# A change to a kernel

A Trainium2 kernel in raw Bass. Each change is traced through the code before it is run; then its result is given, and at the end why.

## The inputs

From the reference program:

~~~python
kernel_name = 'mk_gnn_resnorm_d1_gnn_r64_321fbf'
_drawn_inputs = setup_inputs
def setup_inputs(seed: int=0):
    np.random.seed(seed)
    _w = jnp.asarray
    def _rec_inputs():
        import jax
        import jax.numpy as jnp
        _gk = jax.random.key(seed)
        x = -0.000202 + 1 * jax.random.normal(jax.random.fold_in(_gk, 1), (100000, 256), jnp.float32)
        src = jax.random.randint(jax.random.fold_in(_gk, 2), (25000,), 0, 100000, jnp.int32)
        dst = jnp.minimum((100000 * jax.random.uniform(jax.random.fold_in(_gk, 3), (25000,)) ** 2.0).astype(jnp.int32), 99999)
        _o = jnp.argsort(dst, stable=True)
        src = src[_o]
        dst = dst[_o]
        return (x, src, dst)
    x, src, dst = _rec_inputs()
    def _L0_gnn_setup():
        import jax, jax.numpy as jnp
        import numpy as np
        N_NODES = 25000
        N_EDGES = 6250
        D = 256
        key = jax.random.key(seed)
        k1, k2, k3, k4, k5 = jax.random.split(key, 5)
        feat = jax.random.normal(k1, (N_NODES, D), dtype=jnp.float32)
        src = jax.random.randint(k2, (N_EDGES,), 0, N_NODES, dtype=jnp.int32)
        dst = jax.random.randint(k3, (N_EDGES,), 0, N_NODES, dtype=jnp.int32)
        a = float(np.sqrt(6.0 / (D + D)))
        W1 = jax.random.uniform(k4, (D, D), minval=-a, maxval=a, dtype=jnp.float32)
        W2 = jax.random.uniform(k5, (D, D), minval=-a, maxval=a, dtype=jnp.float32)
        b = jnp.zeros((D,), dtype=jnp.float32)
        return {'feat': feat, 'W1': W1, 'W2': W2, 'b': b, 'src': src, 'dst': dst}
    _L0_gnn_all = _L0_gnn_setup()
    _L0_gnn_in = {k: v for k, v in _L0_gnn_all.items() if k in ('W1', 'W2', 'b')}
    del _L0_gnn_all
    return {'x': x, 'src': src, 'dst': dst, 'L0_gnn_W1': _L0_gnn_in['W1'], 'L0_gnn_W2': _L0_gnn_in['W2'], 'L0_gnn_b': _L0_gnn_in['b']}
def setup_inputs(seed=0):
    import zlib
    import numpy as np
    out = dict(_drawn_inputs(seed))
    spreads = {'L0_gnn_b': (0.0, 0.1)}
    factors = {}
    for name, (base, spread) in spreads.items():
        noise = np.random.default_rng([zlib.crc32(name.encode()), seed]).standard_normal(out[name].shape)
        drawn = base * np.exp(spread * noise) if base else spread * noise
        out[name] = jnp.asarray(drawn.astype(out[name].dtype))
    for name, factor in factors.items():
        out[name] = (out[name] * factor).astype(out[name].dtype)
    return out
~~~

## The kernel

This version passes the check below. Parts that the changes do not touch are left out, as marked.

~~~python
def gnn_resnorm(nc, x, src, dst, w1, w2, b, out):
    from contextlib import ExitStack
    import concourse.bass as bass
    from concourse import mybir
    F32, F16, BF16, I32 = mybir.dt.float32, mybir.dt.float16, mybir.dt.bfloat16, mybir.dt.int32
    ALU = mybir.AluOpType
    ACT = mybir.ActivationFunctionType
    P = 128
    N, D = x.shape
    E = src.shape[0]
    KB = D // P
    TE = P - 1
    USED = -(-E // TE)
    PAIRS = -(-USED // 2)
    TILES = 2 * PAIRS
    TOP = P
    REST = TILES - TOP
    E_LAST = E - (USED - 1) * TE
    LO = 2 * P
    HI = -(-N // LO)
    TABLE = LO * HI
    PAD_SRC = TABLE - 1
    PAD_DST = N + N // 2
    SKIP = 1 << 18
    LN_EPS = 1e-5
    SLOPE = 0.01
    assert PAD_SRC >= N and USED == TILES - 1
    R = 8
    ROWS = P * R
    CHUNKS = N // ROWS
    LEFT = N - CHUNKS * ROWS
    RL = 7
    PL = LEFT // RL
    STEPS = CHUNKS + 1
    NX = 8
    AHEAD = 3
    assert PL * RL == LEFT and PL <= P
    HT = 5
    BATCHES = -(-USED // HT)
    HB = 3
    PER_STEP = 3
    LS = -(-BATCHES // PER_STEP)
    LT = 6
    LOOKS = TILES // LT
    NL = 11
    assert LOOKS * LT == TILES and LOOKS % NL == 0
    KP = 25
    K = 2 * KP
    LEAD = KP - 2
    NM, NA, NZ, NS, NK = 3, 2, 3, 4, 3
    LAST = 9
    def batch(k):
        return range(HT * k, min(HT * (k + 1), USED))
    FIRST_PAIR, EVERY, EARLY = STEPS - 18, 2, 10
    order = []
    for c in range(STEPS + 4):
        order.append(("dense", c))
        if c >= FIRST_PAIR and (c - FIRST_PAIR) % EVERY == 0 and (c - FIRST_PAIR) // EVERY < EARLY:
            order.append(("pair", (c - FIRST_PAIR) // EVERY))
    pairs_in = sum(1 for kind, _ in order if kind == "pair")
    order += [("pair", q) for q in range(pairs_in, PAIRS + LAST + 1)]
    x_chunks = x[0:CHUNKS * ROWS, :].rearrange("(c p r) d -> c p (r d)", p=P, r=R)
    o_chunks = out[0:CHUNKS * ROWS, :].rearrange("(c p r) d -> c p (r d)", p=P, r=R)
    x_left = x[CHUNKS * ROWS:N, :].rearrange("(p r) d -> p (r d)", r=RL)
    o_left = out[CHUNKS * ROWS:N, :].rearrange("(p r) d -> p (r d)", r=RL)
    table = nc.dram_tensor("degree_root_table", (TABLE, 1), F32).ap()
    keys = nc.dram_tensor("edge_keys", (TILES * P,), F32).ap()
    ctx = ExitStack()
    with ctx:
        def sb(name, shape, dt=F32, stack=ctx):
            return stack.enter_context(nc.sbuf_tensor(name, shape, dt))
        def pb(name, shape, dt=F32):
            return ctx.enter_context(nc.psum_tensor(name, shape, dt))
        def sem(name):
            return ctx.enter_context(nc.semaphore(name))
        def sems(name, n):
            return [sem(f"{name}{k}") for k in range(n)]
        ident = sb("ident", [P, P])
        w_sb = sb("w_sb", [P, 2, KB, D])
        ones3 = sb("ones3", [3, P], BF16)
        eps = sb("eps", [P, 1])
        cst = sb("cst", [P, 1, D])
        bias3 = sb("bias3", [3, D], BF16)
        cols = sb("cols", [P, 3, TILES])
        tix = sb("tix", [P, TILES, 2], I32)
        rix = sb("rix", [P, TILES, 2], I32)
# ... lines 87 to 89 left out
        xy = sb("xy", [P, NX, R, D])
        bst = sb("bst", [P, 3, R, 6])
        mv = sb("mv", [P, NX, R, 2])
        std = sb("std", [P, NX, R])
        rstd = sb("rstd", [P, NX, R])
        nmr = sb("nmr", [P, NX, R])
        xd = sb("xd", [P, K, D])
        ss = sb("ss", [P, NS, 2])
        nrm = sb("nrm", [P, NS, 2])
        nrc = sb("nrc", [P, NS, 2])
        unit = sb("unit", [P, NS, 2])
        est = sb("est", [P, NS, 2, 6])
# ... lines 102 to 105 left out
        with ExitStack() as shared:
            iota_i = sb("iota_i", [P, HI], I32, stack=shared)
            bb = sb("bb", [P, D], stack=shared)
            csq = sb("csq", [P, D], stack=shared)
            cn = sb("cn", [P, 4], stack=shared)
            split_f = sb("split_f", [1, 2, D], stack=shared)
            split_h = sb("split_h", [1, 3, D], BF16, stack=shared)
            rows_i = sb("rows_i", [P, 3, 2, P], I32, stack=shared)
            rows_f = sb("rows_f", [P, 3, 2, P], stack=shared)
            rows_k = sb("rows_k", [P, 2, P], stack=shared)
            cols_i = sb("cols_i", [P, 2, TILES], I32, stack=shared)
            hilo_i = sb("hilo_i", [P, 2, 2, TILES], I32, stack=shared)
            same = sb("same", [P, TILES], stack=shared)
        xs = sb("xs", [P, K, D])
        with ExitStack() as early:
            iota_h = sb("iota_h", [P, HI], F16, stack=early)
            hilo = sb("hilo", [P, 2, 2, TILES], stack=early)
# ... lines 123 to 128 left out
        match = sb("match", [P, NM, 2, P])
        ab = sb("ab", [P, NA, 2, 2, KB, P])
        xdt = sb("xdt", [P, 2, 2, KB, P])
        z = sb("z", [P, NZ, 2, D])
        ps = [pb(f"ps{k}", [P, 512]) for k in range(8)]
        hist = ps[6:8]
        ps_s, ps_x, ps_e, ps_c, sq = ps[0:2], ps[2:4], ps[4:6], ps[6], ps[7]
        s_zero = sem("s_zero")
        s_xd_zero = sem("s_xd_zero")
        s_look_one = sem("s_look_one")
# ... lines 139 to 148 left out
        s_csq = sem("s_csq")
# ... lines 150 to 153 left out
        s_hist = sem("s_hist")
# ... lines 155 to 158 left out
        s_store = sems("s_store", NX)
        s_added = sem("s_added")
# ... lines 161 to 165 left out
        s_normed = sem("s_normed")
        s_look = sems("s_look", NL)
        s_lkp = sem("s_lkp")
        s_weight = sem("s_weight")
        s_rowsin = sems("s_rowsin", 8)
        s_kr = sems("s_kr", NK)
        s_match = sem("s_match")
        s_csum = sem("s_csum")
        s_carry = sem("s_carry")
        s_turned = sem("s_turned")
        s_xdt = sem("s_xdt")
        s_sums = sem("s_sums")
        s_ab = sem("s_ab")
        s_emb = sem("s_emb")
        s_z = sem("s_z")
        s_leaky = sem("s_leaky")
# ... lines 182 to 185 left out
        s_y = sem("s_y")
# ... lines 187 to 192 left out
        s_scat = sems("s_scat", 4)
        block = ctx.enter_context(nc.Block())
        def parts(c):
            return (PL, RL) if c == CHUNKS else (P, R)
        def is_chunk(c):
            return 0 <= c < STEPS
        def is_pair(q):
            return 0 <= q < PAIRS
        def rows_in(t):
            return s_rowsin[t % 8], 32 * (t // 8 + 1)
        @block.sync
        def _(sp):
            def load(c):
                slot = c % NX
                pc, rc = parts(c)
                if c >= NX:
                    sp.wait_ge(s_store[slot], 16 * (c // NX))
                sp.dma_start(xy[0:pc, slot, 0:rc, :].rearrange("p r d -> p (r d)"),
                             x_left if pc == PL else x_chunks[c]).then_inc(s_load[slot], 16)
            def store(c):
                slot = c % NX
                pc, rc = parts(c)
                sp.wait_ge(s_normed, c + 1)
                sp.dma_start(o_left if pc == PL else o_chunks[c],
                             xy[0:pc, slot, 0:rc, :].rearrange("p r d -> p (r d)")).then_inc(s_store[slot], 16)
            def load_keys(q):
                if q >= NK:
                    sp.wait_ge(s_match, q - NK + 1)
                sp.dma_start(kr[:, q % NK, :, :].rearrange("p t e -> p (t e)"),
                             keys[bass.ds(q * 2 * P, 2 * P)].rearrange("(o e) -> o e", o=1).to_broadcast([P, 2 * P])
                             ).then_inc(s_kr[q % NK], 16)
# ... lines 224 to 226 left out
                def shifted_rows(first, tiles, width):
                    return bass.AP(tensor=vec.tensor, offset=first * TE - 1 + on, ap=[[TE, tiles], [1, width]])
# ... lines 229 to 242 left out
            def dense_step(c):
                if is_chunk(c + AHEAD):
                    load(c + AHEAD)
                if is_chunk(c - 4):
                    store(c - 4)
            def pair_step(q):
                if is_pair(q + NK):
                    load_keys(q + NK)
# ... lines 251 to 261 left out
                    dense_step(n)
                else:
                    pair_step(n)
            store(STEPS - 1) if ("dense", STEPS + 3) not in order else None
            for slot in range(NX):
                sp.wait_ge(s_store[slot], 16 * (-(-(STEPS - slot) // NX)))
        @block.gpsimd
        def _(pool):
# ... lines 270 to 279 left out
            nc.gpsimd.memset(xd[:, :, :], 0.0).then_inc(s_xd_zero, 1)
            last_entry = pool.to_reg(TABLE - 1)
            last_row = pool.to_reg(N - 1)
            def gather(p):
                for t in (2 * p, 2 * p + 1):
                    if t >= 8:
                        pool.wait_ge(s_rowsin[t % 8], 32 * (t // 8))
                    for k, buf in enumerate((xs, xd)):
                        nc.gpsimd.indirect_dma_start(
                            buf[:, t % K, :], None, x,
                            bass.IndirectOffsetOnAxis(ap=rix[:, t, k:k + 1], axis=0),
                            bounds_check=last_row, oob_is_err=False).then_inc(s_rowsin[t % 8], 16)
            def next_gather(p):
                pool.wait_ge(s_sums, p - KP + 1)
                pool.wait_ge(s_scat[p % 4], 32 * ((p - KP) // 4 + 1))
                gather(p)
            def look_up(g):
                if g >= NL:
                    pool.wait_ge(s_look[g % NL], 32 * LT * (g // NL))
                for t in range(LT * g, LT * (g + 1)):
                    for k in range(2):
                        nc.gpsimd.indirect_dma_start(
                            look[:, t, k:k + 1], None, table,
                            bass.IndirectOffsetOnAxis(ap=tix[:, t, k:k + 1], axis=0),
                            bounds_check=last_entry, oob_is_err=False).then_inc(s_look[g % NL], 16)
            def scatter(p):
                pool.wait_ge(s_done, p + 1)
                if p >= 4:
                    pool.wait_ge(s_scat[p % 4], 32 * (p // 4))
                for t in (2 * p, 2 * p + 1):
                    nc.gpsimd.indirect_dma_start(
                        out, bass.IndirectOffsetOnAxis(ap=rix[:, t, 1:2], axis=0), xd[:, t % K, :], None,
                        bounds_check=last_row, oob_is_err=False).then_inc(s_scat[p % 4], 16)
            pool.wait_ge(s_rix, 2)
            pool.wait_ge(s_keys, 32)
            pool.wait_ge(s_bias3, 48)
            nc.gpsimd.memset(xs[0:1, 0, :], 0.0).then_inc(s_xd_zero, 1)
            pool.wait_ge(s_xd_zero, 2)
            for p in range(KP):
                if BATCHES * p // KP >= 3:
                    pool.wait_ge(s_hist, BATCHES * p // KP - 2)
                gather(p)
            pool.wait_ge(s_table, 32)
            for g in range(LOOKS):
                look_up(g)
            for slot in range(NX):
                pool.wait_ge(s_store[slot], 16 * (-(-(STEPS - slot) // NX)))
            for p in range(PAIRS):
                scatter(p)
                if is_pair(p + LEAD) and p + LEAD >= KP:
                    next_gather(p + LEAD)
            for slot in range(4):
                pool.wait_ge(s_scat[slot], 32 * (-(-(PAIRS - slot) // 4)))
        @block.scalar
        def _(act):
            act.wait_ge(s_leakyb, 1)
            nc.scalar.activation(csq[:, :], cst[:, 0, :], ACT.Square, accum_out=cn[:, 0:1]).then_inc(s_csq, 1)
            act.wait_ge(s_csq, 1)
            nc.scalar.activation(cn[:, 1:2], cn[:, 0:1], ACT.Sqrt).then_inc(s_csq, 1)
            def dense_norm(c, first, last):
                slot = c % NX
                pc, rc = parts(c)
                if first == 0:
                    act.wait_ge(s_rstd, c + 1)
                for r in range(first, min(last, rc)):
                    ins = nc.scalar.activation(xy[0:pc, slot, r, :], xy[0:pc, slot, r, :], ACT.Identity,
                                               scale=rstd[0:pc, slot, r:r + 1], bias=nmr[0:pc, slot, r:r + 1])
                if last == R:
                    ins.then_inc(s_normed, 1)
            def dense_std(c):
                slot = c % NX
                pc, rc = parts(c)
                act.wait_ge(s_var, c + 1)
                nc.scalar.activation(std[0:pc, slot, 0:rc], mv[0:pc, slot, 0:rc, 1], ACT.Sqrt,
                                     bias=eps[0:pc, :]).then_inc(s_std, 1)
            def dense_step(c):
                if is_chunk(c - 3):
                    dense_norm(c - 3, 0, R // 2)
                if is_chunk(c - 2):
                    dense_std(c - 2)
                if is_chunk(c - 3):
                    dense_norm(c - 3, R // 2, R)
            def table_root():
                act.wait_ge(s_clip, 1)
                nc.scalar.activation(root[:, :, :], root[:, :, :], ACT.Sqrt).then_inc(s_root, 1)
                act.wait_ge(s_root, 1)
                for m in range(2):
                    act.dma_start(table[m * P * HI:(m + 1) * P * HI, :].rearrange("(l h) o -> l (h o)", h=HI),
                                  root[:, m, :]).then_inc(s_table, 16)
            def carry(t):
                act.wait_ge(s_csum, t + 1)
                act.wait_ge(*rows_in(t + 1))
                nc.scalar.activation(xs[0:1, (t + 1) % K, :], ps_c[0:1, (t % 2) * D:(t % 2 + 1) * D],
                                     ACT.Copy).then_inc(s_carry, 1)
            def copy_turned(q):
                act.wait_ge(s_turned, q + 1)
                if q >= 2:
                    act.wait_ge(s_ab, q - 1)
                nc.scalar.activation(xdt[:, q % 2, :, :, :].rearrange("p h k e -> p (h k e)"), ps_x[q % 2][:, :],
                                     ACT.Copy).then_inc(s_xdt, 1)
            def copy_emb(q):
                act.wait_ge(s_emb, q + 1)
                if q >= NZ:
                    act.wait_ge(s_y, q - NZ + 1)
                nc.scalar.activation(z[:, q % NZ, :, :].rearrange("p h d -> p (h d)"), ps_e[q % 2][:, :],
                                     ACT.Copy).then_inc(s_z, 1)
            def squares(q):
                act.wait_ge(s_leaky, q + 1)
                if q >= NS:
                    act.wait_ge(s_norm, q - NS + 1)
                for h in range(2):
                    if h or q:
                        act.wait_ge(s_sq, 2 * q + h)
                    nc.scalar.activation(sq[:, 0:D], z[:, q % NZ, h, :], ACT.Square,
                                         accum_out=ss[:, q % NS, h:h + 1]).then_inc(s_sq, 1)
            def norms(q):
                act.wait_ge(s_sq, 2 * q + 2)
                if q >= NS:
                    act.wait_ge(s_clamp, q - NS + 1)
                nc.scalar.activation(nrm[:, q % NS, :], ss[:, q % NS, :], ACT.Sqrt).then_inc(s_norm, 1)
            def edge_std(q):
                act.wait_ge(s_evar, q + 1)
                if q >= NS:
                    act.wait_ge(s_ers, q - NS + 1)
                nc.scalar.activation(esd[:, q % NS, :], emv[:, q % NS, :, 1], ACT.Sqrt, bias=eps[:, :]).then_inc(s_esd, 1)
            def edge_norm(q):
                act.wait_ge(s_enm, q + 1)
                for h in range(2):
                    t = (2 * q + h) % K
                    ins = nc.scalar.activation(xd[:, t, :], xd[:, t, :], ACT.Identity,
                                               scale=ers[:, q % NS, h:h + 1], bias=enm[:, q % NS, h:h + 1])
                ins.then_inc(s_done, 1)
            def pair_step(q):
                if is_pair(q - 4):
                    copy_emb(q - 4)
                if is_pair(q):
                    carry(2 * q)
                if is_pair(q - 1):
                    copy_turned(q - 1)
                if is_pair(q - 5):
                    squares(q - 5)
                if is_pair(q - 8):
                    edge_std(q - 8)
                if is_pair(q) and q < PAIRS - 1:
                    carry(2 * q + 1)
                if is_pair(q - 9):
                    edge_norm(q - 9)
                if is_pair(q - 5):
                    norms(q - 5)
# ... lines 429 to 436 left out
        def _(dve):
            done = [0]
            def setup(ins):
                done[0] += 1
                ins.then_inc(s_setup, 1)
                dve.wait_ge(s_setup, done[0])
            dve.wait_ge(s_bias, 16)
            setup(nc.vector.tensor_copy(split_h[:, 0, :], bb[0:1, :]))
            nc.vector.scalar_tensor_tensor(out=cst[:, 0, :], in0=bb[:, :], scalar=SLOPE, in1=bb[:, :],
                                           op0=ALU.mult, op1=ALU.max).then_inc(s_leakyb, 1)
            setup(nc.vector.tensor_tensor(split_f[:, 0, :], bb[0:1, :], split_h[:, 0, :], ALU.subtract))
            setup(nc.vector.tensor_copy(split_h[:, 1, :], split_f[:, 0, :]))
# ... lines 449 to 452 left out
            dve.wait_ge(s_csq, 2)
            setup(nc.vector.tensor_scalar(cn[:, 2:3], cn[:, 1:2], 1e-12, None, ALU.max))
            setup(nc.vector.reciprocal(cn[:, 3:4], cn[:, 2:3]))
            setup(nc.vector.tensor_scalar(cst[:, 0, :], cst[:, 0, :], cn[:, 3:4], None, ALU.mult))
            dve.wait_ge(s_rows, 12 * 16)
            nc.vector.tensor_copy(rows_f[:, :, :, :], rows_i[:, :, :, :]).then_inc(s_rows_f, 1)
            dve.wait_ge(s_rows_f, 1)
# ... lines 460 to 477 left out
            def table_indices():
                for k in range(2):
                    last = nc.vector.scalar_tensor_tensor(out=tix[:, :, k], in0=hilo[:, 0, k, :], scalar=float(HI),
                                                          in1=hilo[:, 1, k, :], op0=ALU.mult, op1=ALU.add)
                setup(last)
                setup(nc.vector.memset(tix[0:1, :, :], SKIP))
            def one_hots(k):
                if k >= HB:
                    dve.wait_ge(s_hist, k - HB + 1)
                for t in batch(k):
                    nc.vector.tensor_scalar(oh_lo[:, k % HB, t % HT, :], iota_h[:, 0:LO], hilo[:, 0, 0, t:t + 1], None,
                                            ALU.is_equal)
                    last = nc.vector.tensor_scalar(oh_hi[:, k % HB, t % HT, :], iota_h[:, :], hilo[:, 1, 0, t:t + 1], None,
                                                   ALU.is_equal)
                last.then_inc(s_onehot, 1)
            def clip():
                dve.wait_ge(s_hist, BATCHES)
                nc.vector.tensor_scalar(root[:, 0, :], hist[0][:, 0:HI], 1.0, None, ALU.max)
                nc.vector.tensor_scalar(root[:, 1, :], hist[1][:, 0:HI], 1.0, None, ALU.max).then_inc(s_clip, 1)
            def dense_step(c):
                counted = range(PER_STEP * c, min(PER_STEP * (c + 1), BATCHES)) if c >= 0 else range(0)
                if is_chunk(c):
                    slot = c % NX
                    pc, rc = parts(c)
                    dve.wait_ge(s_load[slot], 16 * (c // NX + 1))
                    rows = xy[0:pc, slot, 0:rc, :]
                    nc.vector.tensor_tensor(rows, rows, cst[0:pc, :, :].to_broadcast([pc, rc, D]),
                                            ALU.add).then_inc(s_added, 1)
                for k in counted[0:1]:
                    one_hots(k)
                if is_chunk(c - 3):
                    slot = (c - 3) % NX
                    pc, rc = parts(c - 3)
                    dve.wait_ge(s_recip, c - 2)
                    nc.vector.scalar_tensor_tensor(
                        out=nmr[0:pc, slot, 0:rc], in0=mv[0:pc, slot, 0:rc, 0], scalar=-1.0,
                        in1=rstd[0:pc, slot, 0:rc], op0=ALU.mult, op1=ALU.mult).then_inc(s_rstd, 1)
                if is_chunk(c - 2):
                    slot = (c - 2) % NX
                    pc, rc = parts(c - 2)
                    dve.wait_ge(s_bst, c - 1)
                    for r in range(rc):
                        last = nc.vector.bn_aggr(mv[0:pc, slot, r, :], bst[0:pc, (c - 2) % 3, r, :])
                    last.then_inc(s_var, 1)
                if is_chunk(c - 1):
                    slot = (c - 1) % NX
                    pc, rc = parts(c - 1)
                    dve.wait_ge(s_added, c)
                    for r in range(rc):
                        last = nc.vector.bn_stats(bst[0:pc, (c - 1) % 3, r, :], xy[0:pc, slot, r, :])
                    last.then_inc(s_bst, 1)
                for k in counted[1:]:
                    one_hots(k)
                if is_chunk(c - 2):
                    slot = (c - 2) % NX
                    pc, rc = parts(c - 2)
                    dve.wait_ge(s_std, c - 1)
                    nc.vector.reciprocal(rstd[0:pc, slot, 0:rc], std[0:pc, slot, 0:rc]).then_inc(s_recip, 1)
            def edge_weights(g):
                dve.wait_ge(s_look[g % NL], 32 * LT * (g // NL + 1))
                if g >= 2:
                    dve.wait_ge(s_weight, g - 1)
                nc.vector.tensor_tensor(lk_p[:, g % 2, :], look[:, LT * g:LT * (g + 1), 0], look[:, LT * g:LT * (g + 1), 1],
                                        ALU.mult).then_inc(s_lkp, 1)
            def edge_weights_end(g):
                dve.wait_ge(s_lkp, g + 1)
                nc.vector.reciprocal(weight[:, LT * g:LT * (g + 1)], lk_p[:, g % 2, :]).then_inc(s_weight, 1)
            def match_keys(q):
                dve.wait_ge(s_kr[q % NK], 16 * (q // NK + 1))
                dve.wait_ge(s_weight, (2 * q + 1) // LT + 1)
                if q >= NM:
                    dve.wait_ge(s_sums, q - NM + 1)
                for h in range(2):
                    t = 2 * q + h
                    last = nc.vector.tensor_scalar(match[:, q % NM, h, :], kr[:, q % NK, h, :], cols[:, 1, t:t + 1],
                                                   weight[:, t:t + 1], ALU.is_equal, ALU.mult)
                last.then_inc(s_match, 1)
            def combine(q):
                dve.wait_ge(s_sums, q + 1)
                dve.wait_ge(s_xdt, q + 1)
                if q >= NA:
                    dve.wait_ge(s_emb, q - NA + 1)
                flat = "p h k e -> p (h k e)"
                turned = xdt[:, q % 2, :, :, :].rearrange(flat)
                nc.vector.tensor_tensor(ab[:, q % NA, 0, :, :, :].rearrange(flat), ps_s[q % 2][:, :], turned, ALU.add)
                nc.vector.tensor_tensor(ab[:, q % NA, 1, :, :, :].rearrange(flat), ps_s[q % 2][:, :], turned,
                                        ALU.mult).then_inc(s_ab, 1)
            def pair_step(q):
# ... lines 566 to 599 left out
                if is_pair(q - 5):
                    m = q - 5
                    dve.wait_ge(s_z, m + 1)
                    zm = z[:, m % NZ, :, :].rearrange("p h d -> p (h d)")
                    nc.vector.scalar_tensor_tensor(out=zm, in0=zm, scalar=SLOPE, in1=zm, op0=ALU.mult,
                                                   op1=ALU.max).then_inc(s_leaky, 1)
                if is_pair(q - 2):
                    combine(q - 2)
# ... lines 608 to 616 left out
                if is_pair(q - 6):
                    m = q - 6
                    dve.wait_ge(s_unit, m + 1)
                    for h in range(2):
                        t = (2 * m + h) % K
                        last = nc.vector.scalar_tensor_tensor(out=xd[:, t, :], in0=z[:, m % NZ, h, :],
                                                              scalar=unit[:, m % NS, h:h + 1], in1=xd[:, t, :],
                                                              op0=ALU.mult, op1=ALU.add)
                    last.then_inc(s_y, 1)
                if is_pair(q - 7):
                    m = q - 7
                    dve.wait_ge(s_y, m + 1)
                    if m >= NS:
                        dve.wait_ge(s_evar, m - NS + 1)
                    for h in range(2):
                        last = nc.vector.bn_stats(est[:, m % NS, h, :], xd[:, (2 * m + h) % K, :])
                    last.then_inc(s_est, 1)
            weighed = set()
            for kind, n in order:
# ... lines 636 to 643 left out
        def _(pe):
# ... lines 645 to 656 left out
                                               oh_hi[:, k % HB, t % HT, :], start=t == 0, stop=t == USED - 1)
                ins.then_inc(s_hist, 1)
            def carried(t):
                pe.wait_ge(*rows_in(t))
                if t >= 1:
                    pe.wait_ge(s_carry, t)
                nc.tensor.matmul(ps_c[0:1, (t % 2) * D:(t % 2 + 1) * D], match[:, t // 2 % NM, t % 2, 0:1], xs[:, t % K, :],
                                 start=True, stop=True).then_inc(s_csum, 1)
            def sums(t):
                q, h = t // 2, t % 2
                if h == 0 and q >= 2:
                    pe.wait_ge(s_ab, q - 1)
                if t == TILES - 1:
                    pe.wait_ge(s_carry, t)
                for k in range(KB):
                    at = (h * KB + k) * P
                    last = nc.tensor.matmul(ps_s[q % 2][:, at:at + P], xs[:, t % K, k * P:(k + 1) * P],
                                            match[:, q % NM, h, :], start=True, stop=True)
                if h == 1:
                    last.then_inc(s_sums, 1)
            def turn(q):
                if q >= 2:
                    pe.wait_ge(s_xdt, q - 1)
                for h in range(2):
                    t = 2 * q + h
                    pe.wait_ge(*rows_in(t))
                    for k in range(KB):
                        at = (h * KB + k) * P
                        last = nc.tensor.transpose(ps_x[q % 2][:, at:at + P], xd[:, t % K, k * P:(k + 1) * P], ident[:, :])
                last.then_inc(s_turned, 1)
            def products(q):
                pe.wait_ge(s_ab, q + 1)
                if q >= 2:
                    pe.wait_ge(s_z, q - 1)
                for h in range(2):
                    acc = ps_e[q % 2][:, h * D:(h + 1) * D]
                    for m in range(2):
                        for k in range(KB):
                            nc.tensor.matmul(acc, ab[:, q % NA, m, h, k, :], w_sb[:, m, k, :],
                                             start=(m == 0 and k == 0), stop=False)
                    last = nc.tensor.matmul(acc, ones3[:, :], bias3[:, :], start=False, stop=True)
                last.then_inc(s_emb, 1)
            def pair_step(q):
                if is_pair(q):
                    pe.wait_ge(s_match, q + 1)
                    carried(2 * q)
                if is_pair(q - 1):
                    sums(2 * (q - 1))
                    sums(2 * (q - 1) + 1)
                if is_pair(q) and q < PAIRS - 1:
                    carried(2 * q + 1)
                if is_pair(q):
                    turn(q)
                if is_pair(q - 3):
                    products(q - 3)
            pe.wait_ge(s_w, 32)
# ... lines 713 to 718 left out
_INS = ['x', 'src', 'dst', 'L0_gnn_W1', 'L0_gnn_W2', 'L0_gnn_b']
_OUTS = [((100000, 256), 'float32')]
def kernel(**inputs):
# ... lines 722 to 727 left out
    for name in _INS:
        a = _np.ascontiguousarray(inputs[name])
        arrays[f"in_{name}_dram"] = a
        args.append(nc.dram_tensor(f"in_{name}_dram", a.shape, _mybir.dt.from_np(a.dtype), kind="ExternalInput").ap())
    for i, (shape, dtype) in enumerate(_OUTS):
        dt = _mybir.dt.from_np(_np.dtype(dtype))
        args.append(nc.dram_tensor(f"out_{i}_dram", shape, dt, kind="ExternalOutput").ap())
# ... lines 735 to 739 left out
~~~

## The check

Each version is built for the chip and then run in the instruction-level simulator with its race detector on. The run must end, and the outputs must be finite and agree with the reference within bounds. A version can fail by a data race, a semaphore race, a deadlock, NaN or inf, wrong values, a read of memory that it has not written, or a refusal by the build. The simulator fills memory that was never written with NaN and refuses most reads of bytes that still belong to an earlier tile.

## Change 1, to the kernel above

~~~diff
--- before.py
+++ after.py
@@ -44,14 +44,14 @@
     LOOKS = TILES // LT
     NL = 11
     assert LOOKS * LT == TILES and LOOKS % NL == 0
-    KP = 25
-    K = 2 * KP
-    LEAD = KP - 2
-    NM, NA, NZ, NS, NK = 3, 2, 3, 4, 3
+    XP, DP = 18, 32
+    KX, KD = 2 * XP, 2 * DP
+    EARLY = 10
+    NM, NA, NZ, NE, NS, NK = 3, 2, 2, 4, 4, 3
     LAST = 9
     def batch(k):
         return range(HT * k, min(HT * (k + 1), USED))
-    FIRST_PAIR, EVERY, EARLY = STEPS - 18, 2, 10
+    FIRST_PAIR, EVERY = STEPS - 18, 2
     order = []
     for c in range(STEPS + 4):
         order.append(("dense", c))
@@ -79,7 +79,6 @@
         w_sb = sb("w_sb", [P, 2, KB, D])
         ones3 = sb("ones3", [3, P], BF16)
         eps = sb("eps", [P, 1])
-        cst = sb("cst", [P, 1, D])
         bias3 = sb("bias3", [3, D], BF16)
         cols = sb("cols", [P, 3, TILES])
         tix = sb("tix", [P, TILES, 2], I32)
@@ -93,7 +92,7 @@
         std = sb("std", [P, NX, R])
         rstd = sb("rstd", [P, NX, R])
         nmr = sb("nmr", [P, NX, R])
-        xd = sb("xd", [P, K, D])
+        xd = sb("xd", [P, KD, D])
         ss = sb("ss", [P, NS, 2])
         nrm = sb("nrm", [P, NS, 2])
         nrc = sb("nrc", [P, NS, 2])
@@ -107,6 +106,7 @@
             iota_i = sb("iota_i", [P, HI], I32, stack=shared)
             bb = sb("bb", [P, D], stack=shared)
             csq = sb("csq", [P, D], stack=shared)
+            cst = sb("cst", [P, D], stack=shared)
             cn = sb("cn", [P, 4], stack=shared)
             split_f = sb("split_f", [1, 2, D], stack=shared)
             split_h = sb("split_h", [1, 3, D], BF16, stack=shared)
@@ -116,7 +116,7 @@
             cols_i = sb("cols_i", [P, 2, TILES], I32, stack=shared)
             hilo_i = sb("hilo_i", [P, 2, 2, TILES], I32, stack=shared)
             same = sb("same", [P, TILES], stack=shared)
-        xs = sb("xs", [P, K, D])
+        xs = sb("xs", [P, KX, D])
         with ExitStack() as early:
             iota_h = sb("iota_h", [P, HI], F16, stack=early)
             hilo = sb("hilo", [P, 2, 2, TILES], stack=early)
@@ -130,9 +130,11 @@
         ab = sb("ab", [P, NA, 2, 2, KB, P])
         xdt = sb("xdt", [P, 2, 2, KB, P])
         z = sb("z", [P, NZ, 2, D])
+        sq = sb("sq", [P, D])
         ps = [pb(f"ps{k}", [P, 512]) for k in range(8)]
-        hist = ps[6:8]
-        ps_s, ps_x, ps_e, ps_c, sq = ps[0:2], ps[2:4], ps[4:6], ps[6], ps[7]
+        hist = ps[4:6]
+        ps_s, ps_x, ps_e = ps[0:2], ps[2], (ps[3], ps[4], ps[5], ps[7])
+        ps_c, ps_cst = ps[6][0:1, 0:D], ps[6][:, D:2 * D].rearrange("p (o d) -> p o d", o=1)
         s_zero = sem("s_zero")
         s_xd_zero = sem("s_xd_zero")
         s_look_one = sem("s_look_one")
@@ -167,7 +169,8 @@
         s_look = sems("s_look", NL)
         s_lkp = sem("s_lkp")
         s_weight = sem("s_weight")
-        s_rowsin = sems("s_rowsin", 8)
+        s_xsin = sems("s_xsin", 8)
+        s_xdin = sems("s_xdin", 8)
         s_kr = sems("s_kr", NK)
         s_match = sem("s_match")
         s_csum = sem("s_csum")
@@ -198,8 +201,10 @@
             return 0 <= c < STEPS
         def is_pair(q):
             return 0 <= q < PAIRS
-        def rows_in(t):
-            return s_rowsin[t % 8], 32 * (t // 8 + 1)
+        def sources_in(t):
+            return s_xsin[t % 8], 16 * (t // 8 + 1)
+        def dests_in(t):
+            return s_xdin[t % 8], 16 * (t // 8 + 1)
         @block.sync
         def _(sp):
             def load(c):
@@ -209,12 +214,6 @@
                     sp.wait_ge(s_store[slot], 16 * (c // NX))
                 sp.dma_start(xy[0:pc, slot, 0:rc, :].rearrange("p r d -> p (r d)"),
                              x_left if pc == PL else x_chunks[c]).then_inc(s_load[slot], 16)
-            def store(c):
-                slot = c % NX
-                pc, rc = parts(c)
-                sp.wait_ge(s_normed, c + 1)
-                sp.dma_start(o_left if pc == PL else o_chunks[c],
-                             xy[0:pc, slot, 0:rc, :].rearrange("p r d -> p (r d)")).then_inc(s_store[slot], 16)
             def load_keys(q):
                 if q >= NK:
                     sp.wait_ge(s_match, q - NK + 1)
@@ -243,8 +242,6 @@
             def dense_step(c):
                 if is_chunk(c + AHEAD):
                     load(c + AHEAD)
-                if is_chunk(c - 4):
-                    store(c - 4)
             def pair_step(q):
                 if is_pair(q + NK):
                     load_keys(q + NK)
@@ -262,7 +259,6 @@
                     dense_step(n)
                 else:
                     pair_step(n)
-            store(STEPS - 1) if ("dense", STEPS + 3) not in order else None
             for slot in range(NX):
                 sp.wait_ge(s_store[slot], 16 * (-(-(STEPS - slot) // NX)))
         @block.gpsimd
@@ -280,19 +276,24 @@
             nc.gpsimd.memset(xd[:, :, :], 0.0).then_inc(s_xd_zero, 1)
             last_entry = pool.to_reg(TABLE - 1)
             last_row = pool.to_reg(N - 1)
-            def gather(p):
+            def gather_sources(p):
+                if p >= XP:
+                    pool.wait_ge(s_sums, p - XP + 1)
                 for t in (2 * p, 2 * p + 1):
                     if t >= 8:
-                        pool.wait_ge(s_rowsin[t % 8], 32 * (t // 8))
-                    for k, buf in enumerate((xs, xd)):
-                        nc.gpsimd.indirect_dma_start(
-                            buf[:, t % K, :], None, x,
-                            bass.IndirectOffsetOnAxis(ap=rix[:, t, k:k + 1], axis=0),
-                            bounds_check=last_row, oob_is_err=False).then_inc(s_rowsin[t % 8], 16)
-            def next_gather(p):
-                pool.wait_ge(s_sums, p - KP + 1)
-                pool.wait_ge(s_scat[p % 4], 32 * ((p - KP) // 4 + 1))
-                gather(p)
+                        pool.wait_ge(s_xsin[t % 8], 16 * (t // 8))
+                    nc.gpsimd.indirect_dma_start(
+                        xs[:, t % KX, :], None, x, bass.IndirectOffsetOnAxis(ap=rix[:, t, 0:1], axis=0),
+                        bounds_check=last_row, oob_is_err=False).then_inc(s_xsin[t % 8], 16)
+            def gather_dests(p):
+                if p >= DP:
+                    pool.wait_ge(s_scat[(p - DP) % 4], 32 * ((p - DP) // 4 + 1))
+                for t in (2 * p, 2 * p + 1):
+                    if t >= 8:
+                        pool.wait_ge(s_xdin[t % 8], 16 * (t // 8))
+                    nc.gpsimd.indirect_dma_start(
+                        xd[:, t % KD, :], None, x, bass.IndirectOffsetOnAxis(ap=rix[:, t, 1:2], axis=0),
+                        bounds_check=last_row, oob_is_err=False).then_inc(s_xdin[t % 8], 16)
             def look_up(g):
                 if g >= NL:
                     pool.wait_ge(s_look[g % NL], 32 * LT * (g // NL))
@@ -308,32 +309,37 @@
                     pool.wait_ge(s_scat[p % 4], 32 * (p // 4))
                 for t in (2 * p, 2 * p + 1):
                     nc.gpsimd.indirect_dma_start(
-                        out, bass.IndirectOffsetOnAxis(ap=rix[:, t, 1:2], axis=0), xd[:, t % K, :], None,
+                        out, bass.IndirectOffsetOnAxis(ap=rix[:, t, 1:2], axis=0), xd[:, t % KD, :], None,
                         bounds_check=last_row, oob_is_err=False).then_inc(s_scat[p % 4], 16)
             pool.wait_ge(s_rix, 2)
             pool.wait_ge(s_keys, 32)
             pool.wait_ge(s_bias3, 48)
             nc.gpsimd.memset(xs[0:1, 0, :], 0.0).then_inc(s_xd_zero, 1)
             pool.wait_ge(s_xd_zero, 2)
-            for p in range(KP):
-                if BATCHES * p // KP >= 3:
-                    pool.wait_ge(s_hist, BATCHES * p // KP - 2)
-                gather(p)
+            for p in range(XP):
+                gather_sources(p)
+                gather_dests(p)
+            for p in range(XP, DP):
+                gather_dests(p)
             pool.wait_ge(s_table, 32)
             for g in range(LOOKS):
                 look_up(g)
+            for p in range(XP, XP + EARLY):
+                gather_sources(p)
             for slot in range(NX):
                 pool.wait_ge(s_store[slot], 16 * (-(-(STEPS - slot) // NX)))
             for p in range(PAIRS):
                 scatter(p)
-                if is_pair(p + LEAD) and p + LEAD >= KP:
-                    next_gather(p + LEAD)
+                if p >= 2 and is_pair(p + XP + EARLY - 2):
+                    gather_sources(p + XP + EARLY - 2)
+                if p >= 2 and is_pair(p + DP - 2):
+                    gather_dests(p + DP - 2)
             for slot in range(4):
                 pool.wait_ge(s_scat[slot], 32 * (-(-(PAIRS - slot) // 4)))
         @block.scalar
         def _(act):
             act.wait_ge(s_leakyb, 1)
-            nc.scalar.activation(csq[:, :], cst[:, 0, :], ACT.Square, accum_out=cn[:, 0:1]).then_inc(s_csq, 1)
+            nc.scalar.activation(csq[:, :], cst[:, :], ACT.Square, accum_out=cn[:, 0:1]).then_inc(s_csq, 1)
             act.wait_ge(s_csq, 1)
             nc.scalar.activation(cn[:, 1:2], cn[:, 0:1], ACT.Sqrt).then_inc(s_csq, 1)
             def dense_norm(c, first, last):
@@ -352,9 +358,17 @@
                 act.wait_ge(s_var, c + 1)
                 nc.scalar.activation(std[0:pc, slot, 0:rc], mv[0:pc, slot, 0:rc, 1], ACT.Sqrt,
                                      bias=eps[0:pc, :]).then_inc(s_std, 1)
+            def store(c):
+                slot = c % NX
+                pc, rc = parts(c)
+                act.wait_ge(s_normed, c + 1)
+                act.dma_start(o_left if pc == PL else o_chunks[c],
+                              xy[0:pc, slot, 0:rc, :].rearrange("p r d -> p (r d)")).then_inc(s_store[slot], 16)
             def dense_step(c):
                 if is_chunk(c - 3):
                     dense_norm(c - 3, 0, R // 2)
+                if is_chunk(c - 4):
+                    store(c - 4)
                 if is_chunk(c - 2):
                     dense_std(c - 2)
                 if is_chunk(c - 3):
@@ -368,20 +382,19 @@
                                   root[:, m, :]).then_inc(s_table, 16)
             def carry(t):
                 act.wait_ge(s_csum, t + 1)
-                act.wait_ge(*rows_in(t + 1))
-                nc.scalar.activation(xs[0:1, (t + 1) % K, :], ps_c[0:1, (t % 2) * D:(t % 2 + 1) * D],
-                                     ACT.Copy).then_inc(s_carry, 1)
+                act.wait_ge(*sources_in(t + 1))
+                nc.scalar.activation(xs[0:1, (t + 1) % KX, :], ps_c, ACT.Copy).then_inc(s_carry, 1)
             def copy_turned(q):
                 act.wait_ge(s_turned, q + 1)
                 if q >= 2:
                     act.wait_ge(s_ab, q - 1)
-                nc.scalar.activation(xdt[:, q % 2, :, :, :].rearrange("p h k e -> p (h k e)"), ps_x[q % 2][:, :],
+                nc.scalar.activation(xdt[:, q % 2, :, :, :].rearrange("p h k e -> p (h k e)"), ps_x[:, :],
                                      ACT.Copy).then_inc(s_xdt, 1)
             def copy_emb(q):
                 act.wait_ge(s_emb, q + 1)
                 if q >= NZ:
-                    act.wait_ge(s_y, q - NZ + 1)
-                nc.scalar.activation(z[:, q % NZ, :, :].rearrange("p h d -> p (h d)"), ps_e[q % 2][:, :],
+                    act.wait_ge(s_leaky, q - NZ + 1)
+                nc.scalar.activation(z[:, q % NZ, :, :].rearrange("p h d -> p (h d)"), ps_e[q % NE][:, :],
                                      ACT.Copy).then_inc(s_z, 1)
             def squares(q):
                 act.wait_ge(s_leaky, q + 1)
@@ -390,7 +403,7 @@
                 for h in range(2):
                     if h or q:
                         act.wait_ge(s_sq, 2 * q + h)
-                    nc.scalar.activation(sq[:, 0:D], z[:, q % NZ, h, :], ACT.Square,
+                    nc.scalar.activation(sq[:, :], ps_e[q % NE][:, h * D:(h + 1) * D], ACT.Square,
                                          accum_out=ss[:, q % NS, h:h + 1]).then_inc(s_sq, 1)
             def norms(q):
                 act.wait_ge(s_sq, 2 * q + 2)
@@ -405,7 +418,7 @@
             def edge_norm(q):
                 act.wait_ge(s_enm, q + 1)
                 for h in range(2):
-                    t = (2 * q + h) % K
+                    t = (2 * q + h) % KD
                     ins = nc.scalar.activation(xd[:, t, :], xd[:, t, :], ACT.Identity,
                                                scale=ers[:, q % NS, h:h + 1], bias=enm[:, q % NS, h:h + 1])
                 ins.then_inc(s_done, 1)
@@ -414,14 +427,14 @@
                     copy_emb(q - 4)
                 if is_pair(q):
                     carry(2 * q)
-                if is_pair(q - 1):
-                    copy_turned(q - 1)
                 if is_pair(q - 5):
                     squares(q - 5)
                 if is_pair(q - 8):
                     edge_std(q - 8)
                 if is_pair(q) and q < PAIRS - 1:
                     carry(2 * q + 1)
+                if is_pair(q):
+                    copy_turned(q)
                 if is_pair(q - 9):
                     edge_norm(q - 9)
                 if is_pair(q - 5):
@@ -442,7 +455,7 @@
                 dve.wait_ge(s_setup, done[0])
             dve.wait_ge(s_bias, 16)
             setup(nc.vector.tensor_copy(split_h[:, 0, :], bb[0:1, :]))
-            nc.vector.scalar_tensor_tensor(out=cst[:, 0, :], in0=bb[:, :], scalar=SLOPE, in1=bb[:, :],
+            nc.vector.scalar_tensor_tensor(out=cst[:, :], in0=bb[:, :], scalar=SLOPE, in1=bb[:, :],
                                            op0=ALU.mult, op1=ALU.max).then_inc(s_leakyb, 1)
             setup(nc.vector.tensor_tensor(split_f[:, 0, :], bb[0:1, :], split_h[:, 0, :], ALU.subtract))
             setup(nc.vector.tensor_copy(split_h[:, 1, :], split_f[:, 0, :]))
@@ -453,7 +466,7 @@
             dve.wait_ge(s_csq, 2)
             setup(nc.vector.tensor_scalar(cn[:, 2:3], cn[:, 1:2], 1e-12, None, ALU.max))
             setup(nc.vector.reciprocal(cn[:, 3:4], cn[:, 2:3]))
-            setup(nc.vector.tensor_scalar(cst[:, 0, :], cst[:, 0, :], cn[:, 3:4], None, ALU.mult))
+            setup(nc.vector.tensor_scalar(ps_cst[:, 0, :], cst[:, :], cn[:, 3:4], None, ALU.mult))
             dve.wait_ge(s_rows, 12 * 16)
             nc.vector.tensor_copy(rows_f[:, :, :, :], rows_i[:, :, :, :]).then_inc(s_rows_f, 1)
             dve.wait_ge(s_rows_f, 1)
@@ -501,7 +514,7 @@
                     pc, rc = parts(c)
                     dve.wait_ge(s_load[slot], 16 * (c // NX + 1))
                     rows = xy[0:pc, slot, 0:rc, :]
-                    nc.vector.tensor_tensor(rows, rows, cst[0:pc, :, :].to_broadcast([pc, rc, D]),
+                    nc.vector.tensor_tensor(rows, rows, ps_cst[0:pc, :, :].to_broadcast([pc, rc, D]),
                                             ALU.add).then_inc(s_added, 1)
                 for k in counted[0:1]:
                     one_hots(k)
@@ -600,8 +613,8 @@
                 if is_pair(q - 5):
                     m = q - 5
                     dve.wait_ge(s_z, m + 1)
-                    zm = z[:, m % NZ, :, :].rearrange("p h d -> p (h d)")
-                    nc.vector.scalar_tensor_tensor(out=zm, in0=zm, scalar=SLOPE, in1=zm, op0=ALU.mult,
+                    nc.vector.scalar_tensor_tensor(out=ps_e[m % NE][:, :], in0=ps_e[m % NE][:, :], scalar=SLOPE,
+                                                   in1=z[:, m % NZ, :, :].rearrange("p h d -> p (h d)"), op0=ALU.mult,
                                                    op1=ALU.max).then_inc(s_leaky, 1)
                 if is_pair(q - 2):
                     combine(q - 2)
@@ -618,8 +631,8 @@
                     m = q - 6
                     dve.wait_ge(s_unit, m + 1)
                     for h in range(2):
-                        t = (2 * m + h) % K
-                        last = nc.vector.scalar_tensor_tensor(out=xd[:, t, :], in0=z[:, m % NZ, h, :],
+                        t = (2 * m + h) % KD
+                        last = nc.vector.scalar_tensor_tensor(out=xd[:, t, :], in0=ps_e[m % NE][:, h * D:(h + 1) * D],
                                                               scalar=unit[:, m % NS, h:h + 1], in1=xd[:, t, :],
                                                               op0=ALU.mult, op1=ALU.add)
                     last.then_inc(s_y, 1)
@@ -629,7 +642,7 @@
                     if m >= NS:
                         dve.wait_ge(s_evar, m - NS + 1)
                     for h in range(2):
-                        last = nc.vector.bn_stats(est[:, m % NS, h, :], xd[:, (2 * m + h) % K, :])
+                        last = nc.vector.bn_stats(est[:, m % NS, h, :], xd[:, (2 * m + h) % KD, :])
                     last.then_inc(s_est, 1)
             weighed = set()
             for kind, n in order:
@@ -657,10 +670,10 @@
                                                oh_hi[:, k % HB, t % HT, :], start=t == 0, stop=t == USED - 1)
                 ins.then_inc(s_hist, 1)
             def carried(t):
-                pe.wait_ge(*rows_in(t))
+                pe.wait_ge(*sources_in(t))
                 if t >= 1:
                     pe.wait_ge(s_carry, t)
-                nc.tensor.matmul(ps_c[0:1, (t % 2) * D:(t % 2 + 1) * D], match[:, t // 2 % NM, t % 2, 0:1], xs[:, t % K, :],
+                nc.tensor.matmul(ps_c, match[:, t // 2 % NM, t % 2, 0:1], xs[:, t % KX, :],
                                  start=True, stop=True).then_inc(s_csum, 1)
             def sums(t):
                 q, h = t // 2, t % 2
@@ -670,26 +683,26 @@
                     pe.wait_ge(s_carry, t)
                 for k in range(KB):
                     at = (h * KB + k) * P
-                    last = nc.tensor.matmul(ps_s[q % 2][:, at:at + P], xs[:, t % K, k * P:(k + 1) * P],
+                    last = nc.tensor.matmul(ps_s[q % 2][:, at:at + P], xs[:, t % KX, k * P:(k + 1) * P],
                                             match[:, q % NM, h, :], start=True, stop=True)
                 if h == 1:
                     last.then_inc(s_sums, 1)
             def turn(q):
-                if q >= 2:
-                    pe.wait_ge(s_xdt, q - 1)
+                if q >= 1:
+                    pe.wait_ge(s_xdt, q)
                 for h in range(2):
                     t = 2 * q + h
-                    pe.wait_ge(*rows_in(t))
+                    pe.wait_ge(*dests_in(t))
                     for k in range(KB):
                         at = (h * KB + k) * P
-                        last = nc.tensor.transpose(ps_x[q % 2][:, at:at + P], xd[:, t % K, k * P:(k + 1) * P], ident[:, :])
+                        last = nc.tensor.transpose(ps_x[:, at:at + P], xd[:, t % KD, k * P:(k + 1) * P], ident[:, :])
                 last.then_inc(s_turned, 1)
             def products(q):
                 pe.wait_ge(s_ab, q + 1)
-                if q >= 2:
-                    pe.wait_ge(s_z, q - 1)
+                if q >= NE:
+                    pe.wait_ge(s_y, q - NE + 1)
                 for h in range(2):
-                    acc = ps_e[q % 2][:, h * D:(h + 1) * D]
+                    acc = ps_e[q % NE][:, h * D:(h + 1) * D]
                     for m in range(2):
                         for k in range(KB):
                             nc.tensor.matmul(acc, ab[:, q % NA, m, h, k, :], w_sb[:, m, k, :],
@@ -703,10 +716,10 @@
                 if is_pair(q - 1):
                     sums(2 * (q - 1))
                     sums(2 * (q - 1) + 1)
+                if is_pair(q):
+                    turn(q)
                 if is_pair(q) and q < PAIRS - 1:
                     carried(2 * q + 1)
-                if is_pair(q):
-                    turn(q)
                 if is_pair(q - 3):
                     products(q - 3)
             pe.wait_ge(s_w, 32)
~~~

### Trace

1. Hunks in order.
- Constants: `K` splits into `KX`=36 (xs) and `KD`=64 (xd). `NZ` goes 3→2, and `NE`=4 is new.
- `cst` moves into the `shared` stack; xd becomes 64 slots and xs 36; `sq` becomes an SBUF buffer.
- PSUM: `hist` is banks 4 and 5. `ps_x` is bank 2 alone. `ps_e` is banks 3, 4, 5, 7. `ps_c` is bank 6, partition 0, columns 0:256. `ps_cst` is bank 6, all partitions, columns 256:512.
- `s_rowsin` splits into `s_xsin` and `s_xdin`.
- Stores move from sync to scalar.
- The gathers split; the `s_hist` pacing goes.
- Scalar: carry, copy_turned (one step earlier), copy_emb, squares.
- Vector: the dense add reads `ps_cst`; leaky and y use `ps_e`.
- Tensor: carried, turn (now before the second carried) and products get new waits; turn and products change banks.

2. Sizes. N=100000 and ROWS=1024 give CHUNKS=97, STEPS=98, FIRST_PAIR=80. E=25000 and TE=127 give USED=197, TILES=198, PAIRS=99. Per partition xs falls by 14 KiB and xd rises by 14 KiB. z falls by 2 KiB, sq adds 1 KiB in the region laid over `early`, and cst leaves the permanent part. The permanent part does not grow.

3. Do the split gather semaphores count correctly? Tile t adds 16 to `s_xsin[t % 8]` and 16 to `s_xdin[t % 8]`. Tile 0 needs 16, tile 8 needs 32, tile 197 (slot 5, t//8=24) needs 400. `pool.wait_ge(s_xsin[t % 8], 16 * (t // 8))` keeps one gather in flight per semaphore. The Trainium skill's DMA page warns that two DMAs in flight sharing one semaphore can satisfy a wait early; that line prevents it.

4. Is every tile gathered before use, with no slot overwritten? Sources 0..17 come first, 18..27 before the scatters, then p+26 from p=2, so 28 onwards. Destinations 0..31 come first, then p+30 from p=2, so 32 onwards. `gather_sources(18)` waits `s_sums` 1, so pair 0 has finished reading xs. `gather_sources(27)` waits `s_sums` 10, met in tensor pair step 10. That step follows the dense phase and needs no scatter, since pair 10 is already loaded. `gather_dests(32)` waits `s_scat[0]` 32, which is scatter 0. At p=2, scatter 2 needs step 11 of the pipeline, for which sources through 27 are present. The last trip stops at `is_pair`. No cycle appears here.

5. Does the new turn order lock? Tensor `turn(q)` waits `s_xdt` q, given by `copy_turned(q-1)`, the scalar engine's step q-1. `copy_turned(q)` waits `s_ab` q-1, from `combine(q-2)` in Vector step q; that needs sums and copy_turned of step q-1 or earlier. At q=2: combine(0) needs `s_sums` 1 (tensor step 1) and `s_xdt` 1 (scalar step 0). Tensor `turn(2)` precedes `carried(5)`, while scalar `carry(5)` precedes `copy_turned(2)`; of the scalar engine, `turn(2)` waits only for `copy_turned(1)`. The printed waits form no cycle.

6. Are the four ps_e banks ordered? Pair m: products, copy_emb (`s_emb`), leaky (`s_z`) writing PSUM, squares (`s_leaky`), y (`s_unit`). products(4) reuses bank 3 after `pe.wait_ge(s_y, 1)`. Leaky computes max(0.01·ps_e, z) with one PSUM and one SBUF input in fp32, which the Vector engine may do. z slot q%2 is reused after `s_leaky` q-1, its last reader. `hist` shares banks 4 and 5 with pairs 1 and 2, but products(1) follows weights looked up in a table built after `clip`. This closes.

7. Are the moved stores safe? Scalar `store(c)` waits `s_normed` c+1, incremented in its own previous dense step; dense step 101 stores chunk 97. The load of c+3 waits for the store of c-5, which scalar issues in step c-1. This closes.

8. Is the shared memory dead before the early gathers? cst's last reader is the `setup(...)` writing `ps_cst`, waited on by Vector itself. The removed `s_hist` pacing had also delayed xs slots 4 and up, laid over `hilo_i` and `same`. Whether `s_rix` comes after their last use is in the omitted lines, so this is left undecided.

9. What about bank 6? `ps_cst` is written once by Vector in setup, before reads. Then every dense step up to 97 reads it:
`nc.vector.tensor_tensor(rows, rows, ps_cst[0:pc, :, :].to_broadcast([pc, rc, D]), ALU.add)`, after only `dve.wait_ge(s_load[slot], 16 * (c // NX + 1))`.
Do any pair steps run while dense steps remain? Yes: the order puts pair 0 after dense 80, pair 1 after dense 82, up to pair 9 after dense 98; chunks 81..97 are still added in between.

10. The bits first: `carried` uses `start=True` on partition 0. The skill's PSUM page says such a matmul clears written-bits and not data, so the constant survives. The values are not the trouble.

11. Is the access itself ordered? Take pair 0. Tensor waits `s_match` 1 and `sources_in(0)`, then writes `ps_c` in bank 6, partition 0. Scalar waits `s_csum` 1 and reads it; tensor turns, then `carried(1)` writes it again. Vector, once match 0 is issued, has no combine, leaky or y work at q=0 (all need q≥2), and goes to dense step 81. Its add is the first instruction there and waits only for `s_load[1]`, 176. Nothing waits for `s_csum` or `s_carry`. The later `s_std` wait in dense step 81 stands behind the add. So the Vector read of bank 6, partitions 0..127, can run together with the tensor write and the scalar read of bank 6, partition 0.

12. Do different columns save it? The skill's PSUM page says two engines on the same bank and 32-partition quadrant collide whatever the columns, reads against reads included, and the hardware does not arbitrate. Columns 0:256 and 256:512 lie in one 2 KiB bank, and partition 0 is in quadrant 0 of both. Before the change, cst was in SBUF and Vector did not touch bank 6 during pairs.

13. Could hidden Vector lines order it? For q=0 a wait on `s_carry` or a tail semaphore would be needed before dense 81; no printed wait supplies one, and norms, std and emb of pair 0 belong to later steps.

14. Weighing: the rings, banks 3 to 5 and 7, and stores close. The unseen lifetime of `hilo_i` is only possible. Bank 6 is unordered between Vector and both tensor and scalar from pair 0 through the interleaved dense steps. The expected first failure is a PSUM bank conflict reported as a race; the remaining doubt is whether the detector works by bank rather than by bytes.

Verdict before the run: it fails with a data race (chance of passing: 27 in 100).

### Result

The version failed with a data race.

~~~text
PsumBankConflict: PSUM bank conflict (core 0): PE WRITE(ps6) and the earlier DVE READ(ps6) both use PSUM bank 6, partitions 0-31, and nothing orders them: the earlier instruction is DVE instruction #1943 and engine PE is only synchronized with DVE instructions through #1940.
Prior Instruction I-8589 : DVE TensorTensor wait:S[s_load1]>=176 out=[dt.float32@xy_set+2048:[[16384, 128], [1, 2048]]] in=[dt.float32@xy_set+2048:[[16384, 128], [1, 2048]], dt.float32@ps6_set+256:[[512, 128], [0, 8], [1, 256]]] op=AluOpType.add  update:S[s_added]++1
Current Instruction I-13064 :  PE Matmult wait:S[s_xsin0]>=16 out=[dt.float32@ps6_set:[[512, 1], [1, 256]]] in=[dt.float32@xs_set:[[9216, 128], [1, 256]], dt.float32@match_set:[[768, 128], [1, 1]]] start_tensor_calc=True stop_tensor_calc=True tile_size=(128, 32) tile_position=(0, 0)  update:S[s_csum]++1
~~~

## Trying a fix

Steps 11 and 12 found this: DVE #1943 reads `ps6` from column 256 after `s_load1` 176, while the PE matmul writes columns 0:256 with DVE known only through #1940. The normalised constant needs storage outside the pairs' banks; permanent SBUF supplies it, since pairs use all eight.

~~~diff
--- before.py
+++ after.py
@@ -80,4 +80,5 @@
         ones3 = sb("ones3", [3, P], BF16)
         eps = sb("eps", [P, 1])
+        cst_n = sb("cst_n", [P, 1, D])
         bias3 = sb("bias3", [3, D], BF16)
         cols = sb("cols", [P, 3, TILES])
@@ -135,5 +136,5 @@
         hist = ps[4:6]
         ps_s, ps_x, ps_e = ps[0:2], ps[2], (ps[3], ps[4], ps[5], ps[7])
-        ps_c, ps_cst = ps[6][0:1, 0:D], ps[6][:, D:2 * D].rearrange("p (o d) -> p o d", o=1)
+        ps_c = ps[6][0:1, 0:D]
         s_zero = sem("s_zero")
         s_xd_zero = sem("s_xd_zero")
@@ -467,5 +468,5 @@
             setup(nc.vector.tensor_scalar(cn[:, 2:3], cn[:, 1:2], 1e-12, None, ALU.max))
             setup(nc.vector.reciprocal(cn[:, 3:4], cn[:, 2:3]))
-            setup(nc.vector.tensor_scalar(ps_cst[:, 0, :], cst[:, :], cn[:, 3:4], None, ALU.mult))
+            setup(nc.vector.tensor_scalar(cst_n[:, 0, :], cst[:, :], cn[:, 3:4], None, ALU.mult))
             dve.wait_ge(s_rows, 12 * 16)
             nc.vector.tensor_copy(rows_f[:, :, :, :], rows_i[:, :, :, :]).then_inc(s_rows_f, 1)
@@ -515,5 +516,5 @@
                     dve.wait_ge(s_load[slot], 16 * (c // NX + 1))
                     rows = xy[0:pc, slot, 0:rc, :]
-                    nc.vector.tensor_tensor(rows, rows, ps_cst[0:pc, :, :].to_broadcast([pc, rc, D]),
+                    nc.vector.tensor_tensor(rows, rows, cst_n[0:pc, :, :].to_broadcast([pc, rc, D]),
                                             ALU.add).then_inc(s_added, 1)
                 for k in counted[0:1]:
~~~

Vector no longer touches bank 6, so tensor and scalar use it alone, ordered by `s_csum` and `s_carry`. The permanent part grows 1 KiB, back to its old total, and the tail stays 1 KiB smaller than before, so space should suffice. Temporary `cst` stays in `shared`, which keeps the overlays' relative offsets. A later race in the four `ps_e` banks or the split gathers could have been hidden, but their printed waits close. Chance of passing: 85 in 100.

The patched version passed the check.

The run confirms that with `cst_n` in SBUF the reported conflict is gone and no further fault shows; the patched version was not run on a chip. The patch cures the fault and adds no wait. It gives up the constant's place in PSUM and 1 KiB of SBUF. "Outside the pairs' banks" is stricter than needed: in bank 6 the constant would also be safe if waits kept each dense add apart from the carry matmuls and from the scalar copies out of that bank. That version was not run.

## Why change 1 failed

The deciding rule stands in the Trainium skill's PSUM page: two engines in one bank and 32-partition quadrant conflict, disjoint columns included. Before the change these lines were protected by placement, with the constant in SBUF.

A chip would be exposed as well: that page says the hardware does not arbitrate, raises an error, and colliding reads mostly return wrong data. Whether these two overlap in time on a chip was not run.

The trace in hindsight. Steps 11 and 12 decided it.

Step 8 is loose: "xs slots 4 and up, laid over `hilo_i` and `same`". The dropped pacing did begin at pair 2, tile 4, but by the printed sizes 16,988 bytes precede `hilo_i` after the change, so without padding it begins under slot 16. Its lifetime doubt rested on left-out lines; the patched version does not bring that pacing back, and it passed.

Steps 6, 11 and 13 lean partly on omitted Vector pair code; the message confirms 11 and 13 for the dense add of chunk 81 against the matmul of `carried(0)`. It does not report the scalar read of `ps_c`, which rests on the printed waits. It also settles step 14's doubt: the detector goes by bank and partitions.

To carry over. When a constant moves into the spare columns of a PSUM bank, list every engine that touches that bank and quadrant while the constant is read, and find a wait for each pair; disjoint columns order nothing.
